# Mamba layer with top-2 mixture of experts and normalised combine

A Trainium2 kernel in raw Bass, and a series of changes to it. Each change is traced through the code, then its result is given.

The kernel runs in four phases: `setup` loads weights and builds constants, `mamba` scans the sequence in 8 blocks of 512 tokens and routes token rows to experts, `experts` processes 71 slots of 128 rows, and `combine` adds two expert outputs per token to the residual and normalises. Each phase opens a block with one instruction stream per engine that it uses, and inside a block every cross-engine order is an explicit semaphore count. Recurrence rows, expert weights and output blocks rotate through small rings such as `S_RING`, `W_RING` and the 8 slots of `combine`. Before a ring slot is reused, the writer waits for a count that is raised after the last read of that slot. Tables made at the end of `mamba` tell the expert phase which expert and which rows each slot holds.

## The inputs

The reference program's inputs, by name, type and shape:

~~~text
L0_attn_x: float32 [4, 1024, 256]
L0_attn_W_in: float32 [1024, 256]
L0_attn_conv_w: float32 [512, 1, 4]
L0_attn_conv_b: float32 [512]
L0_attn_W_x: float32 [33, 512]
L0_attn_W_dt: float32 [512, 1]
L0_attn_b_dt: float32 [512]
L0_attn_A_log: float32 [16]
L0_attn_D: float32 [512]
L0_attn_W_out: float32 [256, 512]
L0_ffn_router_w: float32 [8, 256]
L0_ffn_expert_w1: float32 [8, 1024, 256]
L0_ffn_expert_b1: float32 [8, 1024]
L0_ffn_expert_w2: float32 [8, 256, 1024]
L0_ffn_expert_b2: float32 [8, 256]
~~~

## The kernel

This version passes the check below. Parts that the changes do not touch are left out, as marked.

~~~python
from contextlib import ExitStack
import numpy as np
import concourse.bass as bass
from concourse import mybir
ALU = mybir.AluOpType
ACT = mybir.ActivationFunctionType
AXX = mybir.AxisListType.X
F32 = mybir.dt.float32
I32 = mybir.dt.int32
U32 = mybir.dt.uint32
F32R = mybir.dt.float32r
P = 128
SEQS, SEQ, DIM = 4, 1024, 256
INNER, STATE, TAPS = 512, 16, 4
FF, EXPERTS, TOPK = 1024, 8, 2
TOKENS = SEQS * SEQ
T = 512
BLOCKS = TOKENS // T
KC = DIM // P
EC = INNER // P
TT = T // P
ROW = DIM + 4
REGION = TOKENS + P
SLOTS = TOKENS * TOPK // P + EXPERTS - 1
TRASH = TOKENS * TOPK
EPS = 1e-5
S_RING = 4
P_RING = 3
B_RING = 3
C_RING = 2
C_LAG = 2
DA_RING = 3
PIECES, PW = 16, 256
W_LOADS = 4
W_RING = 3
Y_RING = 4
X_RING = 4
OWN_INPUTS = 1
def hold(eng, held):
    eng.sem_inc(held, 1)
def setup(nc, d, t):
    with ExitStack() as ctx:
        loaded = ctx.enter_context(nc.semaphore("setup_loaded"))
        pool_done = ctx.enter_context(nc.semaphore("setup_pool"))
        exp_done = ctx.enter_context(nc.semaphore("setup_exp"))
        dve_done = ctx.enter_context(nc.semaphore("setup_dve"))
        block = ctx.enter_context(nc.Block())
        loads = [(t.w_in, d.w_in.rearrange("(k p) n -> p k n", p=P)),
                 (t.conv_w, d.conv_w), (t.conv_b, d.conv_b),
                 (t.w_x, d.w_x.rearrange("(c p) n -> p c n", p=P)),
                 (t.w_dt, d.w_dt), (t.dt_col, d.dt_col), (t.b_dt, d.b_dt),
                 (t.neg_a, d.a_log.partition_broadcast(P)),
                 (t.d_col, d.d_skip),
                 (t.w_out, d.w_out.rearrange("(c p) n -> p c n", p=P)),
                 (t.router, d.router.rearrange("(k p) n -> p k n", p=P)),
                 (t.x_t[:, 0], d.x_t[0])]
        @block.sync
        def _(sp):
            for dst, src in loads:
                sp.dma_start(dst[:], src).then_inc(loaded, 16)
        @block.gpsimd
        def _(pool):
            nc.gpsimd.memset(t.ident[:], 0.0).then_inc(pool_done, 1)
            nc.gpsimd.memset(t.before[:], 1.0).then_inc(pool_done, 1)
            nc.gpsimd.memset(t.ones[:], 1.0).then_inc(pool_done, 1)
            nc.gpsimd.memset(t.minus_half[:], -0.5).then_inc(pool_done, 1)
            nc.gpsimd.iota(t.iota_e[:], pattern=[[1, EXPERTS]], base=0, channel_multiplier=0).then_inc(pool_done, 1)
            nc.gpsimd.iota(t.iota_t[:], pattern=[[2 * P, TT]], base=0, channel_multiplier=2).then_inc(pool_done, 1)
            pool.wait_ge(pool_done, 6)
            nc.gpsimd.affine_select(out=t.ident[:], in_=t.ident[:], compare_op=ALU.not_equal, fill=1.0, base=0,
                                    pattern=[[-1, P]], channel_multiplier=1).then_inc(pool_done, 1)
            nc.gpsimd.affine_select(out=t.before[:], in_=t.before[:], compare_op=ALU.is_gt, fill=0.0, base=0,
                                    pattern=[[1, P]], channel_multiplier=-1).then_inc(pool_done, 1)
        @block.scalar
        def _(act):
            act.wait_ge(loaded, 16 * len(loads))
            nc.scalar.activation(t.neg_a[:], t.neg_a[:], ACT.Exp).then_inc(exp_done, 1)
            act.wait_ge(pool_done, 8)
            for c in range(EC):
                nc.scalar.activation(t.w_xdt[:, c, :], t.ones[:], ACT.Identity, scale=t.dt_col[:, c:c + 1])\
                    .then_inc(exp_done, 1)
            act.wait_ge(exp_done, 1 + EC)
        @block.vector
        def _(dve):
            nc.vector.memset(t.zeros[:], 0.0)
            nc.vector.memset(t.base[:], 0.0)
            dve.wait_ge(pool_done, 8)
            nc.vector.tensor_copy(t.iota_ef[:], t.iota_e[:])
            nc.vector.tensor_copy(t.token2[:], t.iota_t[:])
            dve.wait_ge(loaded, 16 * len(loads))
            for c in range(EC):
                nc.vector.tensor_scalar(t.diag_d[:, c, :], t.ident[:], t.d_col[:, c:c + 1], None, ALU.mult)
            dve.wait_ge(exp_done, 1)
            nc.vector.tensor_scalar(t.neg_a[:], t.neg_a[:], -1.0, None, ALU.mult)
            nc.vector.memset(t.xp[:, :, T:T + TAPS - 1], 0.0).then_inc(dve_done, 1)
            dve.wait_ge(dve_done, 1)
def mamba(nc, d, t):
    with ExitStack() as ctx:
        def sb(name, shape, dt=F32):
            return ctx.enter_context(nc.sbuf_tensor(name, shape, dt))
        def ps(name, shape):
            return ctx.enter_context(nc.psum_tensor(name, shape, F32))
        def sem(name):
            return ctx.enter_context(nc.semaphore(name))
        x_t = t.x_t
        x_tok = sb("x_tok", [P, TT, DIM])
        xc = sb("xc", [P, 2, EC, T])
        dt = sb("dt", [P, 2, EC, T])
        u = sb("u", [P, 2, EC, T])
        ssm = sb("ssm", [2 * STATE, T])
        cut = [0]
        def view(*shape):
            size = int(np.prod(shape))
            at, cut[0] = cut[0], cut[0] + size
            assert cut[0] <= t.arena.shape[1]
            names = "abcd"[:len(shape)]
            return t.arena[:, at:at + size].rearrange(
                f"p ({' '.join(names)}) -> p {' '.join(names)}", **dict(zip(names, shape)))
        scan = view(S_RING, EC, T + 1)
# ... lines 120 to 130 left out
        stats = sb("stats", [P, TT, 6])
        mv = sb("mv", [P, TT, 2])
        var = sb("var", [P, 2 * TT])
        rstd = sb("rstd", [P, TT])
        shift = sb("shift", [P, TT])
# ... lines 136 to 147 left out
        MAX_J = TOKENS // P
# ... lines 149 to 154 left out
        over = view(EXPERTS, MAX_J)
        n_slots = view(EXPERTS)
        ends = view(EXPERTS)
        passed = view(SLOTS, EXPERTS)
# ... lines 159 to 228 left out
        def earlier(i, n, k):
            return (i, n - k) if n >= k else (i - 1, n - k + STATE)
        def slot_before(i, n, ring):
            return (i, n - ring) if n >= ring else (i - 1, max(m for m in range(STATE) if m % ring == n))
        def known_past(i):
            return not isinstance(i, int) or i >= 0
# ... lines 235 to 241 left out
        def wait_hc(eng, i, n):
            if known_past(i):
                eng.wait_ge(hc_done, STATE * i + n + 1)
        def wait_past(eng, s, per, i, n):
            if known_past(i):
                eng.wait_ge(s, per * i + n)
        def wait_slot(eng, s, i, n, ring):
            a, b = slot_before(i, n, ring)
            wait_past(eng, s, STATE, a, b + 1)
        def wait_row(eng, loaded, i, n):
            ring = len(loaded)
            a_block = len(range(n % ring, STATE, ring))
            eng.wait_ge(loaded[n % ring], 16 * a_block * i + 16 * (n // ring + 1))
        def steps(eng, step):
            step(-1, 1, False, True, False, False)
# ... lines 257 to 266 left out
        def store_tails(eng, experts):
            eng.wait_ge(tails_known, 1)
            for e in experts:
                row = eng.value_load(t.tail_at[0:1, e:e + 1], min_val=0, max_val=EXPERTS * REGION)
                eng.dma_start(d.rows[bass.ds(row, P), :], tail_row[:]).then_inc(tails_stored, 16)
        @block.sync
        def _(sp):
            def step(i, half, scans, front, back, place):
                f, r, fp, rp = i + 1, i - 1, 1 - half, 1 - half
                if front and not (isinstance(f, int) and f == 0):
                    wait_past(sp, sum_done, STATE, f - 2, KC * EC + 2)
                    hold(sp, held_sp)
                    sp.dma_start(x_t[:, fp], d.x_t[f]).then_inc(xt_loaded[fp], 16)
                if back:
                    wait_past(sp, pre_done, TT, r - 1, TT)
                    hold(sp, held_sp)
                    sp.dma_start(x_tok[:], d.x_tok[r]).then_inc(xtok_loaded, 16)
                def load_b(n):
                    if n == 0:
                        sp.wait_ge(bc_stored, 16 * i + 16)
                        hold(sp, held_sp)
                    wait_dbx(sp, *slot_before(i, n, B_RING))
                    hold(sp, held_sp)
                    sp.dma_start(b_row[:, n % B_RING], d.bc[i, n, :].partition_broadcast(P))\
                        .then_inc(b_loaded[n % B_RING], 16)
                def load_c(i, n):
                    wait_hc(sp, *earlier(i, n, C_RING))
                    hold(sp, held_sp)
                    sp.dma_start(c_row[:, n % C_RING], d.bc[i, STATE + n, :].partition_broadcast(P))\
                        .then_inc(c_loaded[n % C_RING], 16)
                for n in range(STATE):
                    if back and n < C_LAG:
                        load_c(i - 1, n - C_LAG + STATE)
                    if scans:
                        if n >= C_LAG:
                            load_c(i, n - C_LAG)
                        load_b(n)
            sp.sem_inc(xt_loaded[0], 16)
            steps(sp, step)
            sp.wait_ge(sum_done, STATE * BLOCKS)
            for k in range(2):
                sp.wait_ge(parts_stored[k], 16 * PIECES // 2)
            for m in range(W_LOADS):
                lo, hi = m * PIECES // W_LOADS, (m + 1) * PIECES // W_LOADS
                sp.dma_start(t.w[:, 0, lo:hi].rearrange("p q h n -> p q (h n)"),
                             d.parts[0, lo:hi].rearrange("q p h n -> p q (h n)")).then_inc(first_loaded, 16)
            store_tails(sp, range(0, EXPERTS // 2))
            sp.dma_start(d.rows[EXPERTS * REGION:EXPERTS * REGION + P, :], tail_row[:]).then_inc(tails_stored, 16)
            sp.wait_ge(first_loaded, 16 * W_LOADS)
            sp.wait_ge(tails_stored, 16 * (EXPERTS + 1))
# ... lines 317 to 435 left out
        def _(act):
            def step(i, half, scans, front, back, place):
                f, r, fp, par = i + 1, i - 1, 1 - half, half
                def halo():
                    wait_past(act, tap_done, (TAPS - 1) * EC, f - 1, (TAPS - 1) * EC)
                    wait_past(act, dt_done, 1, f - 1, 1)
                    src = t.xp[:, :, T:T + TAPS - 1] if fp == 1 else t.zeros[:, :, 0:TAPS - 1]
                    nc.scalar.copy(t.xp[:, :, 0:TAPS - 1], src).then_inc(halo_done, 1)
# ... lines 444 to 452 left out
                def silu():
                    act.wait_ge(tap_done, (TAPS - 1) * EC * (f + 1))
                    nc.scalar.activation(xc[:, fp], xc[:, fp], ACT.Silu).then_inc(silu_done, 1)
# ... lines 456 to 462 left out
                def normed():
                    act.wait_ge(rstd_done, 2 * (r + 1))
                    for j in range(TT):
                        nc.scalar.activation(xrow[:, 1 - half, j, 0:DIM], xrow[:, 1 - half, j, 0:DIM], ACT.Identity,
                                             bias=shift[:, j:j + 1], scale=rstd[:, j:j + 1]).then_inc(x1_done, 1)
                def store_x1():
                    act.wait_ge(x1_done, TT * r + TT)
                    hold(act, held_act)
                    act.dma_start(d.x1[r], xrow[:, 1 - half, :, 0:DIM]).then_inc(x1_stored[1 - half], 16)
                def z_parts(c):
                    act.wait_ge(z_done, f + 1)
                    if c == 0:
                        wait_past(act, decay_done, STATE, f - 2, STATE)
                    nc.scalar.activation(t.xp[:, c, 0:T], in_ps[:, 0, :], ACT.Abs,
                                         bias=t.b_dt[:, c:c + 1], scale=t.w_dt[:, c:c + 1]).then_inc(z_read, 1)
                    nc.scalar.activation(dt[:, fp, c, :], in_ps[:, 0, :], ACT.Relu,
                                         bias=t.b_dt[:, c:c + 1], scale=t.w_dt[:, c:c + 1]).then_inc(z_read, 1)
                def soft_tail():
                    act.wait_ge(z_read, 2 * EC * (f + 1))
                    nc.scalar.activation(t.xp[:, :, 0:T], t.xp[:, :, 0:T], ACT.Exp, scale=-1.0).then_inc(ln_done, 1)
                    act.wait_ge(ln_done, 2 * f + 1)
                    nc.scalar.activation(t.xp[:, :, 0:T], t.xp[:, :, 0:T], ACT.Ln, bias=t.ones[:, 0:1])\
                        .then_inc(ln_done, 1)
# ... lines 486 to 492 left out
                def carry_out(n):
                    act.wait_ge(scan_done, STATE * i + n + 1)
                    nc.scalar.copy(carry[:, n, :].unsqueeze(2), scan[:, n % S_RING, :, T:T + 1])\
                        .then_inc(carried_out, 1)
                def decays(n):
                    if n == 0:
                        act.wait_ge(dt_done, i + 1)
                    wait_slot(act, scan_done, i, n, DA_RING)
                    nc.scalar.activation(decay[:, n % DA_RING, :, 1:], dt[:, par], ACT.Exp,
                                         scale=t.neg_a[:, n:n + 1]).then_inc(decay_done, 1)
                def y_silu():
                    act.wait_ge(sum_done, STATE * (r + 1))
                    wait_past(act, outproj_done, 2, r - 1, 2)
                    nc.scalar.activation(ys[:], y_ps[:], ACT.Silu).then_inc(ys_done, 1)
# ... lines 507 to 512 left out
                def router_exp():
                    act.wait_ge(shifted, i - 1)
                    nc.scalar.activation(ex[:], ex[:], ACT.Exp).then_inc(ex_done, 1)
# ... lines 516 to 585 left out
        LINKS = 11
        PLACE_LINKS = 6
        @block.vector
        def _(dve):
            def step(i, half, scans, front, back, place):
# ... lines 591 to 601 left out
                def step_sizes():
# ... lines 603 to 605 left out
                    wait_dbx(dve, f - 2, STATE - 1)
                    nc.vector.tensor_tensor(u[:, fp], dt[:, fp], xc[:, fp], ALU.mult).then_inc(u_done, 1)
                def dbx(n):
                    wait_row(dve, b_loaded, i, n)
# ... lines 610 to 621 left out
                def recurrence(n):
# ... lines 623 to 626 left out
                    nc.vector.tensor_tensor_scan(line, decay[:, n % DA_RING].rearrange("p c t -> p (c t)"), line,
                                                 0.0, ALU.mult, ALU.add).then_inc(scan_done, 1)
                def residual(j):
                    dve.wait_ge(outproj_done, 2 * r + j // 2 + 1)
# ... lines 631 to 638 left out
                def moments(j):
                    dve.wait_ge(pre_done, TT * r + j + 1)
                    nc.vector.bn_stats(stats[:, j, :], xrow[:, rp, j, 0:DIM]).then_inc(stats_done, 1)
                def variance():
                    dve.wait_ge(stats_done, TT * (r + 1))
                    wait_past(dve, x1_done, TT, r - 1, TT)
                    hold(dve, held_dve)
# ... lines 646 to 649 left out
                    nc.vector.tensor_scalar(var[:, TT:], mv[:, :, 0], -1.0, None, ALU.mult)
                    nc.vector.tensor_scalar(var[:, 0:TT], mv[:, :, 1], EPS, None, ALU.add).then_inc(norm_chain, 1)
                links, placed = [0], [0]
                def link(ins):
                    links[0] += 1
                    ins.then_inc(route, 1)
                    dve.wait_ge(route, LINKS * (i - 2) + links[0])
                def place_link(ins):
                    placed[0] += 1
                    ins.then_inc(place_chain, 1)
                    dve.wait_ge(place_chain, PLACE_LINKS * (i - 2) + placed[0])
                def router_shift():
# ... lines 662 to 696 left out
                def router_place():
# ... lines 698 to 703 left out
                    for k in range(TOPK):
                        place_link(nc.vector.tensor_tensor(onehot[:, :, k, :], onehot[:, :, k, :], rank[:], ALU.mult))
                    place_link(nc.vector.tensor_reduce(rk[:], onehot[:], AXX, ALU.add))
                    place_link(nc.vector.scalar_tensor_tensor(out=rk[:], in0=ek[:], scalar=float(REGION), in1=rk[:],
                                                        op0=ALU.mult, op1=ALU.add))
                    nc.vector.tensor_copy(pos[:, par], rk[:])
                    nc.vector.tensor_copy(xrow[:, par, :, DIM:DIM + 2], wk[:, :, 0:1].broadcast_to([P, TT, 2]))
# ... lines 711 to 713 left out
                    nc.vector.tensor_copy(xrow[:, par, :, DIM + 1], ek[:, :, 0])
                    nc.vector.tensor_scalar(t.token2[:], t.token2[:], float(TOPK * T), None, ALU.add)\
                        .then_inc(pos_done, 1)
                    dve.wait_ge(pos_done, i - 1)
                    assert placed[0] == PLACE_LINKS, placed
                for n in range(STATE):
                    if scans:
# ... lines 721 to 723 left out
                        if n >= 1:
                            hc(n - 1)
                    if place and n == 3:
                        router_shift()
                    if front:
                        if 4 <= n <= 7:
                            for k in range(1, TAPS):
                                tap(n - 4, k)
                    if back and (n == 5 or n == 9):
                        for j in range(2) if n == 5 else range(2, TT):
                            residual(j)
                        for j in range(2) if n == 5 else range(2, TT):
                            moments(j)
                    if place and n == 8:
                        router_top()
                    if back:
                        if n == 10:
                            variance()
                    if place and n == 13:
                        router_place()
                    if front and n == 14:
                        step_sizes()
                if scans:
                    hc(STATE - 1)
            def tables():
                links = [0]
                def link(ins):
                    links[0] += 1
                    ins.then_inc(chain, 1)
                    dve.wait_ge(chain, links[0])
                dve.wait_ge(made, 4)
                dve.wait_ge(sum_done, STATE * BLOCKS)
                link(nc.vector.tensor_copy(tail_f[:], tail_i[:]))
                link(nc.vector.memset(tail_row[:], 0.0))
                link(nc.vector.memset(tail_row[:, DIM + 1:DIM + 2], -1.0))
                link(nc.vector.tensor_copy(tail_row[:, DIM + 3:DIM + 4], pad_i[:]))
                link(nc.vector.tensor_tensor(tail_f[:], tail_f[:], t.base[:], ALU.add))
                nc.vector.tensor_copy(t.tail_at[:], tail_f[:]).then_inc(tails_known, 1)
                link(nc.vector.tensor_copy(thresholds[:], thresholds_i[:]))
                link(nc.vector.tensor_copy(t.slot_f[:], slot_i[:]))
                link(nc.vector.tensor_tensor(over[:], t.base[:].unsqueeze(2).broadcast_to([P, EXPERTS, MAX_J]),
                                             thresholds[:].unsqueeze(1).broadcast_to([P, EXPERTS, MAX_J]), ALU.is_gt))
                link(nc.vector.tensor_reduce(n_slots[:], over[:], AXX, ALU.add))
                link(nc.vector.tensor_scalar(n_slots[:], n_slots[:], 1.0, None, ALU.max))
                link(nc.vector.tensor_tensor_scan(ends[:], t.ones[:, 0:EXPERTS], n_slots[:], 0.0, ALU.mult, ALU.add))
                link(nc.vector.tensor_tensor(passed[:], t.slot_f[:].unsqueeze(2).broadcast_to([P, SLOTS, EXPERTS]),
                                             ends[:].unsqueeze(1).broadcast_to([P, SLOTS, EXPERTS]), ALU.is_ge))
                link(nc.vector.tensor_reduce(t.slot_e[:], passed[:], AXX, ALU.add))
                link(nc.vector.tensor_tensor(passed[:], passed[:],
                                             n_slots[:].unsqueeze(1).broadcast_to([P, SLOTS, EXPERTS]), ALU.mult))
                link(nc.vector.tensor_reduce(slot_start[:], passed[:], AXX, ALU.add))
                link(nc.vector.tensor_scalar(slot_valid[:], t.slot_e[:], float(EXPERTS), None, ALU.is_lt))
                link(nc.vector.tensor_tensor(slot_start[:], t.slot_f[:], slot_start[:], ALU.subtract))
                link(nc.vector.tensor_scalar(slot_start[:], slot_start[:], float(P), None, ALU.mult))
                link(nc.vector.scalar_tensor_tensor(out=slot_start[:], in0=t.slot_e[:], scalar=float(REGION),
                                                    in1=slot_start[:], op0=ALU.mult, op1=ALU.add))
                link(nc.vector.tensor_tensor(slot_start[:], slot_start[:], slot_valid[:], ALU.mult))
                link(nc.vector.tensor_scalar(t.slot_e[:], t.slot_e[:], float(EXPERTS - 1), None, ALU.min))
                link(nc.vector.tensor_scalar(slot_valid[:], slot_valid[:], -float(EXPERTS * REGION),
                                             float(EXPERTS * REGION), ALU.mult, ALU.add))
                link(nc.vector.tensor_tensor(slot_start[:], slot_start[:], slot_valid[:], ALU.add))
                link(nc.vector.tensor_scalar(t.slot_f[:], t.slot_f[:], float(P), None, ALU.mult))
                link(nc.vector.tensor_copy(t.slot_ei[:], t.slot_e[:]))
                link(nc.vector.tensor_scalar(t.ends_i[:], ends[:], 1.0, None, ALU.add))
                link(nc.vector.tensor_copy(t.slot_row[:], slot_start[:]))
            nc.vector.memset(member[:, TT, :], 0.0)
# ... lines 790 to 795 left out
        def _(pool):
            def step(i, half, scans, front, back, place):
                f, r, par, rp = i + 1, i - 1, half, 1 - half
                def dbx(n):
# ... lines 800 to 803 left out
                    nc.gpsimd.tensor_tensor(scan[:, n % S_RING, :, 1:], u[:, par],
                                            b_row[:, n % B_RING:n % B_RING + 1, :].broadcast_to([P, EC, T]), ALU.mult)\
                        .then_inc(dbx_pool, 1)
                def rstds():
                    pool.wait_ge(norm_chain, 2 * r + 2)
                    nc.gpsimd.tensor_tensor(rstd[:], var[:, 0:TT], t.minus_half[:], ALU.pow).then_inc(rstd_done, 1)
                    pool.wait_ge(rstd_done, 2 * r + 1)
                    nc.gpsimd.tensor_tensor(shift[:], var[:, TT:], rstd[:], ALU.mult).then_inc(rstd_done, 1)
                def low_part(a, n):
                    pool.wait_ge(high_done, PIECES * a + n + 1)
                    nc.gpsimd.tensor_tensor(parts[:, n % 2, 1].bitcast(F32R), raw[:, n % 2], parts[:, n % 2, 0],
                                            ALU.subtract).then_inc(low_done, 1)
                def send_rows(b, k, j):
# ... lines 817 to 820 left out
                    for c in range(TOPK):
                        pool.indirect_dma_start(
                            out=d.rows, out_offset=bass.IndirectOffsetOnAxis(ap=pos[:, k, j, c:c + 1], axis=0),
                            in_=xrow[:, k, j, :], in_offset=None)\
                            .then_inc((early_sent if j < TT // 2 else late_sent)[k], 16)
                def sent(sems, free):
                    pool.wait_ge(sems[rp], 4 * TT * TOPK * (i - 3 - rp) + 8 * TT * TOPK)
                    pool.sem_inc(free, 1)
# ... lines 829 to 855 left out
            for j in range(2, TT):
                for c in range(TOPK):
                    pool.indirect_dma_start(
                        out=d.rows, out_offset=bass.IndirectOffsetOnAxis(ap=pos[:, 1, j, c:c + 1], axis=0),
                        in_=xrow[:, 1, j, :], in_offset=None).then_inc(late_sent[1], 16)
            for k in range(2):
                pool.wait_ge(early_sent[k], 8 * TT * TOPK * BLOCKS // 2)
                pool.wait_ge(late_sent[k], 8 * TT * TOPK * BLOCKS // 2)
def experts(nc, d, t):
    with ExitStack() as ctx:
        def sb(name, shape, dt=F32):
            return ctx.enter_context(nc.sbuf_tensor(name, shape, dt))
        def ps(name, shape):
            return ctx.enter_context(nc.psum_tensor(name, shape, F32))
        def sem(name):
            return ctx.enter_context(nc.semaphore(name))
        b1 = sb("b1", [P, EXPERTS, FF])
        b2 = sb("b2", [P, EXPERTS, DIM])
        FC = FF // P
# ... lines 875 to 908 left out
        HALF = FF // 2
        PRODUCTS = ((0, 0), (0, 1), (1, 0))
        def wait_x(eng, s, k):
            eng.wait_ge(x_loaded[k], (16 // X_RING) * (s - k) + 16)
        @block.sync
        def _(sp):
            def load_expert(e):
                sp.dma_start(b1[:, e], d.b1[e].partition_broadcast(P)).then_inc(w_loaded[e], 16)
                sp.dma_start(b2[:, e], d.b2[e].partition_broadcast(P)).then_inc(w_loaded[e], 16)
                loads = W_LOADS if e > 0 else 0
                for m in range(loads):
                    lo, hi = m * PIECES // W_LOADS, (m + 1) * PIECES // W_LOADS
                    sp.wait_ge(w_loaded[e], 16 * (m + 2))
                    sp.dma_start(t.w[:, e % W_RING, lo:hi].rearrange("p q h n -> p q (h n)"),
                                 d.parts[e, lo:hi].rearrange("q p h n -> p q (h n)")).then_inc(w_loaded[e], 16)
                sp.wait_ge(w_loaded[e], 16 * (loads + 2))
                sp.sem_inc(w_ready, 1)
            load_expert(0)
            for k in range(X_RING):
                sp.wait_ge(x_loaded[k], 16)
            for e in range(1, W_RING):
                load_expert(e)
            for b in range(BLOCKS):
                sp.dma_start(t.x1[:, b], d.x1[b]).then_inc(x1_loaded, 16)
                sp.wait_ge(x1_loaded, 16 * (b + 1))
            for e in range(W_RING, EXPERTS):
                end = sp.value_load(t.ends_i[0:1, e - W_RING:e - W_RING + 1], min_val=1, max_val=SLOTS + 1)
                sp.wait_ge(y_ps_done, end)
                hold(sp, held_sp)
                load_expert(e)
        @block.gpsimd
        def _(pool):
            pool.sem_inc(y_free, Y_RING)
            def load_x(s, k):
                if not isinstance(s, int) or s >= X_RING:
                    pool.wait_ge(xt_done, s - (X_RING - 1))
                    pool.wait_ge(tag_chain, 4 * (s - X_RING) + 4)
                    hold(pool, held_pool)
                row = pool.value_load(t.slot_row[0:1, bass.ds(s, 1)], min_val=0, max_val=EXPERTS * REGION)
                pool.dma_start(xg[:, k], d.rows[bass.ds(row, P), :]).then_inc(x_loaded[k], 16)
            for s in range(X_RING):
                load_x(s, s)
            def send(s, k):
                if not isinstance(s, int) or s >= Y_RING:
                    pool.wait_ge(y_sent[k], (16 // Y_RING) * (s - k))
                    pool.sem_inc(y_free, 1)
                pool.wait_ge(y_done, s + 1)
                hold(pool, held_pool)
                pool.indirect_dma_start(out=d.y, out_offset=bass.IndirectOffsetOnAxis(ap=dest[:, k:k + 1], axis=0),
                                        in_=y[:, k, :], in_offset=None).then_inc(y_sent[k], 16)
            for s in range(X_RING):
                send(s, s % Y_RING)
                load_x(s + X_RING, s)
            with nc.Fori(1, SLOTS // X_RING - 1, engines=(pool.engine,), hint_back_edge=True) as q:
                for m in range(X_RING):
                    send(X_RING * q + m, m % Y_RING)
                    load_x(X_RING * q + (m + X_RING), m)
            for s in range(X_RING * (SLOTS // X_RING - 1), SLOTS):
                send(s, s % Y_RING)
                if s + X_RING < SLOTS:
                    load_x(s + X_RING, s % X_RING)
            for k in range(Y_RING):
                pool.wait_ge(y_sent[k], 16 * len(range(k, SLOTS, Y_RING)))
        @block.scalar
        def _(act):
            def read_xt(s, k):
                act.wait_ge(xt_done, s + 1)
                if not isinstance(s, int) or s >= 2:
                    act.wait_ge(h_ps_done, 2 * (s - 1))
                nc.scalar.copy(xg_t[:, k, 0].rearrange("p k q -> p (k q)"), xt_ps[:, 0:KC * P]).then_inc(x_high, 1)
            def gelu(s):
                for g in range(2):
                    act.wait_ge(ht_ps_done, 2 * s + g + 1)
                    if g == 0 and (not isinstance(s, int) or s >= 1):
                        act.wait_ge(y_ps_done, s + 1)
                    lo, hi = g * FC // 2, (g + 1) * FC // 2
                    nc.scalar.activation(h_t[:, lo:hi, :], ht_ps[:, lo:hi, :], ACT.Gelu).then_inc(gelu_done, 1)
                    act.wait_ge(gelu_done, 2 * s + g + 1)
                    nc.scalar.copy(h_parts[:, 0, lo:hi, :], h_t[:, lo:hi, :]).then_inc(h_high, 1)
            read_xt(0, 0)
            read_xt(1, 1)
            gelu(0)
            read_xt(2, 0)
            with nc.Fori(0, SLOTS // 2 - 2, engines=(act.engine,), hint_back_edge=True) as q:
                gelu(2 * q + 1)
                read_xt(2 * q + 3, 1)
                gelu(2 * q + 2)
                read_xt(2 * q + 4, 0)
            for s in range(2 * (SLOTS // 2) - 3, SLOTS):
                gelu(s)
                if s + 2 < SLOTS:
                    read_xt(s + 2, s % 2)
        @block.tensor
        def _(pe):
# ... lines 1003 to 1009 left out
            def expert_of(s):
                return pe.value_load(t.slot_ei[0:1, bass.ds(s, 1)], min_val=0, max_val=EXPERTS - 1)
            def up(s, k, e, after=None):
                pe.wait_ge(w_ready, e + 1)
                pe.wait_ge(x_low, s + 1)
# ... lines 1015 to 1073 left out
        def _(dve):
# ... lines 1075 to 1093 left out
            def expert_of(s):
                return dve.value_load(t.slot_ei[0:1, bass.ds(s, 1)], min_val=0, max_val=EXPERTS - 1)
            def bias_h(s, e):
                for g in range(2):
                    dve.wait_ge(h_ps_done, 2 * s + g + 1)
                    if not isinstance(s, int) or s >= 1:
                        dve.wait_ge(ht_ps_done, 2 * s - 1 + g)
                    nc.vector.tensor_tensor(h[:, g * HALF:(g + 1) * HALF], h_ps[:, g, :],
                                            b1[:, bass.ds(e, 1), g * HALF:(g + 1) * HALF].squeeze(1),
                                            ALU.add).then_inc(h_done, 1)
            def x_rest(s, k):
                dve.wait_ge(x_high, s + 1)
                nc.vector.tensor_tensor(xg_t[:, k, 1].rearrange("p k q -> p (k q)"), xt_ps[:, 0:KC * P],
                                        xg_t[:, k, 0].rearrange("p k q -> p (k q)").bitcast(F32), ALU.subtract)\
                    .then_inc(x_low, 1)
# ... lines 1109 to 1114 left out
            def bias_y(s, k, e):
# ... lines 1116 to 1119 left out
                dve.wait_ge(tag_chain, 4 * s + 4)
                nc.vector.tensor_scalar(y[:, k, :], y[:, k, :], tags[:, k, 3:4], None, ALU.mult)\
                    .then_inc(y_done, 1)
            dve.sem_inc(y_biased, 1)
# ... lines 1124 to 1138 left out
            slot(1, 1)
            with nc.Fori(0, (SLOTS - 4) // X_RING, engines=(dve.engine,), hint_back_edge=True) as q:
                for m in range(X_RING):
                    slot(X_RING * q + (2 + m), (2 + m) % X_RING)
            for s in range(2 + (SLOTS - 4) // X_RING * X_RING, SLOTS):
                slot(s, s % X_RING, turn=(s + 2 < SLOTS), first=(s + 1 < SLOTS))
def combine(nc, d, t):
    with ExitStack() as ctx:
        G = 2
        N = TOKENS // P // G
        B = 8
        ye = ctx.enter_context(nc.sbuf_tensor("c_y", [P, B, G, TOPK, DIM], F32))
        o = ctx.enter_context(nc.sbuf_tensor("c_o", [P, B, G, DIM], F32))
        stats = ctx.enter_context(nc.sbuf_tensor("c_stats", [P, G, 6], F32))
        mv = ctx.enter_context(nc.sbuf_tensor("c_mv", [P, G, 2], F32))
        var = ctx.enter_context(nc.sbuf_tensor("c_var", [P, B, 2, G], F32))
        rstd = ctx.enter_context(nc.sbuf_tensor("c_rstd", [P, B, 2, G], F32))
        sem = lambda name: ctx.enter_context(nc.semaphore(name))
        loaded = [sem(f"c_loaded{k}") for k in range(B)]
        stored = [sem(f"c_stored{k}") for k in range(B)]
        added = sem("c_added")
        chain = sem("c_chain")
        rstd_done = sem("c_rstd_done")
        o_done = sem("c_o_done")
        block = ctx.enter_context(nc.Block())
        y_v = d.y[0:TRASH, :].rearrange("(i p k) n -> p i k n", p=P, k=TOPK)
        o_v = d.out.rearrange("(i p) n -> p i n", p=P)
        @block.sync
        def _(sp):
            for m in range(N):
                if m >= B:
                    sp.wait_ge(added, m - B + 1)
                sp.dma_start(ye[:, m % B], y_v[:, G * m:G * m + G]).then_inc(loaded[m % B], 16)
        @block.gpsimd
        def _(pool):
            def add(m):
                pool.wait_ge(loaded[m % B], 16 * (m // B + 1))
                if m >= B:
                    pool.wait_ge(stored[m % B], 16 * (m // B))
                nc.gpsimd.tensor_tensor(o[:, m % B], ye[:, m % B, :, 0, :], ye[:, m % B, :, 1, :], ALU.add)\
                    .then_inc(added, 1)
            def rstds(m):
                b = m % B
                pool.wait_ge(chain, 5 * m + 5)
                nc.gpsimd.tensor_tensor(rstd[:, b, 0], var[:, b, 0], t.minus_half[:, 0:G], ALU.pow)\
                    .then_inc(rstd_done, 1)
                pool.wait_ge(rstd_done, 2 * m + 1)
                nc.gpsimd.tensor_tensor(rstd[:, b, 1], var[:, b, 1], rstd[:, b, 0], ALU.mult)\
                    .then_inc(rstd_done, 1)
            add(0)
            add(1)
            for m in range(N):
                if m + 2 < N:
                    add(m + 2)
                rstds(m)
        @block.vector
        def _(dve):
            for m in range(N):
                b = m % B
                links = [5 * m]
                def link(ins):
                    links[0] += 1
                    ins.then_inc(chain, 1)
                    dve.wait_ge(chain, links[0])
                dve.wait_ge(added, m + 1)
                blk, j = divmod(G * m, TT)
                link(nc.vector.tensor_tensor(o[:, b], o[:, b], t.x1[:, blk, j:j + G, :], ALU.add))
                for g in range(G):
                    last = nc.vector.bn_stats(stats[:, g, :], o[:, b, g, :])
                link(last)
                for g in range(G):
                    last = nc.vector.bn_aggr(mv[:, g, :], stats[:, g, :])
                link(last)
                if m >= B:
                    dve.wait_ge(rstd_done, 2 * (m - B) + 2)
                nc.vector.tensor_scalar(var[:, b, 1], mv[:, :, 0], -1.0, None, ALU.mult).then_inc(chain, 1)
                nc.vector.tensor_scalar(var[:, b, 0], mv[:, :, 1], EPS, None, ALU.add).then_inc(chain, 1)
        @block.scalar
        def _(act):
            for m in range(N):
                b = m % B
                act.wait_ge(rstd_done, 2 * m + 2)
                for g in range(G):
                    nc.scalar.activation(o[:, b, g, :], o[:, b, g, :], ACT.Identity, bias=rstd[:, b, 1, g:g + 1],
                                         scale=rstd[:, b, 0, g:g + 1]).then_inc(o_done, 1)
                act.wait_ge(o_done, 2 * m + 2)
                act.dma_start(o_v[:, G * m:G * m + G, :], o[:, b]).then_inc(stored[b], 16)
            for k in range(B):
                act.wait_ge(stored[k], 16 * len(range(k, N, B)))
class Names:
    pass
def build(nc, d):
    assert EXPERTS == BLOCKS and PIECES == STATE and PW == DIM
    d.bc = nc.dram_tensor("bc_rows", [BLOCKS, 2 * STATE, T], F32, kind="Internal").ap()
    d.parts = nc.dram_tensor("weight_parts", [EXPERTS, PIECES, P, 2, PW], F32, kind="Internal").ap()
    d.x1 = nc.dram_tensor("x1_rows", [BLOCKS, P, TT, DIM], F32, kind="Internal").ap()
    d.rows = nc.dram_tensor("expert_rows", [EXPERTS * REGION + P, ROW], F32, kind="Internal").ap()
    d.y = nc.dram_tensor("expert_out", [TRASH + SLOTS * P, DIM], F32, kind="Internal").ap()
    t = Names()
    with ExitStack() as ctx:
        def sb(name, shape, dt=F32):
            return ctx.enter_context(nc.sbuf_tensor(name, shape, dt))
        t.ident = sb("ident", [P, P])
        t.before = sb("before", [P, P])
        t.ones = sb("ones", [P, P])
        t.minus_half = sb("minus_half", [P, TT])
        t.iota_e = sb("iota_e", [P, EXPERTS], I32)
# ... lines 1246 to 1255 left out
        weights = W_RING * PIECES * 2 * PW
        t.arena = sb("arena", [P, max(weights, (S_RING + DA_RING) * EC * (T + 1) + (P_RING * EC + B_RING + C_RING) * T
                                      + 6 * PW)])
        t.w = t.arena[:, 0:weights].rearrange("p (r q h n) -> p r q h n", r=W_RING, q=PIECES, h=2)
        with ExitStack() as phase:
            def sb(name, shape, dt=F32):
                return phase.enter_context(nc.sbuf_tensor(name, shape, dt))
# ... lines 1263 to 1266 left out
            t.w_dt = sb("w_dt", [P, EC])
            t.w_xdt = sb("w_xdt", [P, EC, P])
            t.dt_col = sb("dt_col", [P, EC])
            t.b_dt = sb("b_dt", [P, EC])
            t.neg_a = sb("neg_a", [P, STATE])
            t.d_col = sb("d_col", [P, EC])
            t.diag_d = sb("diag_d", [P, EC, P])
# ... lines 1274 to 1280 left out
        t.x1 = ctx.enter_context(nc.sbuf_tensor("x1", [P, BLOCKS, TT, DIM], F32))
        experts(nc, d, t)
        combine(nc, d, t)
def kernel(L0_attn_x, L0_attn_W_in, L0_attn_conv_w, L0_attn_conv_b, L0_attn_W_x, L0_attn_W_dt, L0_attn_b_dt,
# ... lines 1285 to 1288 left out
    def lay(a):
        return np.ascontiguousarray(a)
    def columns(a):
        return lay(a.reshape(EC, P, -1).transpose(1, 0, 2))
# ... lines 1293 to 1318 left out
    d.x_t = nc.dram_tensor("in_x_t", arrays["in_x_t"].shape, F32, kind="ExternalInput").ap()
    d.x_tok = nc.dram_tensor("in_x_tok", arrays["in_x_tok"].shape, F32, kind="ExternalInput").ap()
    d.w_in = nc.dram_tensor("in_w_in", arrays["in_w_in"].shape, F32, kind="ExternalInput").ap()
    d.conv_w = nc.dram_tensor("in_conv_w", arrays["in_conv_w"].shape, F32, kind="ExternalInput").ap()
    d.conv_b = nc.dram_tensor("in_conv_b", arrays["in_conv_b"].shape, F32, kind="ExternalInput").ap()
    d.w_x = nc.dram_tensor("in_w_x", arrays["in_w_x"].shape, F32, kind="ExternalInput").ap()
    d.w_dt = nc.dram_tensor("in_w_dt", arrays["in_w_dt"].shape, F32, kind="ExternalInput").ap()
    d.dt_col = nc.dram_tensor("in_dt_col", arrays["in_dt_col"].shape, F32, kind="ExternalInput").ap()
    d.b_dt = nc.dram_tensor("in_b_dt", arrays["in_b_dt"].shape, F32, kind="ExternalInput").ap()
    d.a_log = nc.dram_tensor("in_a_log", arrays["in_a_log"].shape, F32, kind="ExternalInput").ap()
    d.d_skip = nc.dram_tensor("in_d_skip", arrays["in_d_skip"].shape, F32, kind="ExternalInput").ap()
    d.w_out = nc.dram_tensor("in_w_out", arrays["in_w_out"].shape, F32, kind="ExternalInput").ap()
    d.router = nc.dram_tensor("in_router", arrays["in_router"].shape, F32, kind="ExternalInput").ap()
    d.pieces = nc.dram_tensor("in_pieces", arrays["in_pieces"].shape, F32, kind="ExternalInput").ap()
    d.b1 = nc.dram_tensor("in_b1", arrays["in_b1"].shape, F32, kind="ExternalInput").ap()
    d.b2 = nc.dram_tensor("in_b2", arrays["in_b2"].shape, F32, kind="ExternalInput").ap()
    d.out = nc.dram_tensor("out_0", (TOKENS, DIM), F32, kind="ExternalOutput").ap()
# ... lines 1336 to 1339 left out
~~~

## The check

Each version is built for the chip and then run in the instruction-level simulator with its race detector on. The run must end, and the outputs must be finite and agree with the reference within bounds. A version can fail by a data race (a PSUM bank conflict among them), a semaphore race, a deadlock, NaN or inf, wrong values, a read of memory that it has not written, or a refusal by the build. The simulator fills memory that was never written with NaN and refuses most reads of bytes that still belong to an earlier tile.

## Change 1, to the kernel above

~~~diff
--- before.py
+++ after.py
@@ -75,11 +75,6 @@
         def _(act):
             act.wait_ge(loaded, 16 * len(loads))
             nc.scalar.activation(t.neg_a[:], t.neg_a[:], ACT.Exp).then_inc(exp_done, 1)
-            act.wait_ge(pool_done, 8)
-            for c in range(EC):
-                nc.scalar.activation(t.w_xdt[:, c, :], t.ones[:], ACT.Identity, scale=t.dt_col[:, c:c + 1])\
-                    .then_inc(exp_done, 1)
-            act.wait_ge(exp_done, 1 + EC)
         @block.vector
         def _(dve):
             nc.vector.memset(t.zeros[:], 0.0)
@@ -87,11 +82,11 @@
             dve.wait_ge(pool_done, 8)
             nc.vector.tensor_copy(t.iota_ef[:], t.iota_e[:])
             nc.vector.tensor_copy(t.token2[:], t.iota_t[:])
-            dve.wait_ge(loaded, 16 * len(loads))
+            dve.wait_ge(exp_done, 1)
+            nc.vector.tensor_scalar(t.neg_a[:], t.neg_a[:], -1.0, None, ALU.mult)
             for c in range(EC):
                 nc.vector.tensor_scalar(t.diag_d[:, c, :], t.ident[:], t.d_col[:, c:c + 1], None, ALU.mult)
-            dve.wait_ge(exp_done, 1)
-            nc.vector.tensor_scalar(t.neg_a[:], t.neg_a[:], -1.0, None, ALU.mult)
+                nc.vector.tensor_scalar(t.w_xdt[:, c, :], t.ones[:], t.dt_col[:, c:c + 1], None, ALU.mult)
             nc.vector.memset(t.xp[:, :, T:T + TAPS - 1], 0.0).then_inc(dve_done, 1)
             dve.wait_ge(dve_done, 1)
 def mamba(nc, d, t):
@@ -1157,17 +1152,23 @@
         loaded = [sem(f"c_loaded{k}") for k in range(B)]
         stored = [sem(f"c_stored{k}") for k in range(B)]
         added = sem("c_added")
-        chain = sem("c_chain")
+        own_added = sem("c_own_added")
+        x_added = sem("c_x_added")
+        stats_done = sem("c_stats_done")
+        mv_done = sem("c_mv_done")
+        var_done = sem("c_var_done")
         rstd_done = sem("c_rstd_done")
         o_done = sem("c_o_done")
         block = ctx.enter_context(nc.Block())
+        def own(m):
+            return m % 4 == 2
         y_v = d.y[0:TRASH, :].rearrange("(i p k) n -> p i k n", p=P, k=TOPK)
         o_v = d.out.rearrange("(i p) n -> p i n", p=P)
         @block.sync
         def _(sp):
             for m in range(N):
                 if m >= B:
-                    sp.wait_ge(added, m - B + 1)
+                    sp.wait_ge(x_added, m - B + 1)
                 sp.dma_start(ye[:, m % B], y_v[:, G * m:G * m + G]).then_inc(loaded[m % B], 16)
         @block.gpsimd
         def _(pool):
@@ -1179,7 +1180,7 @@
                     .then_inc(added, 1)
             def rstds(m):
                 b = m % B
-                pool.wait_ge(chain, 5 * m + 5)
+                pool.wait_ge(var_done, 2 * m + 2)
                 nc.gpsimd.tensor_tensor(rstd[:, b, 0], var[:, b, 0], t.minus_half[:, 0:G], ALU.pow)\
                     .then_inc(rstd_done, 1)
                 pool.wait_ge(rstd_done, 2 * m + 1)
@@ -1193,26 +1194,37 @@
                 rstds(m)
         @block.vector
         def _(dve):
+            def sum_up(m):
+                b = m % B
+                if own(m):
+                    dve.wait_ge(loaded[b], 16 * (m // B + 1))
+                    if m >= B:
+                        dve.wait_ge(stored[b], 16 * (m // B))
+                    nc.vector.tensor_tensor(o[:, b], ye[:, b, :, 0, :], ye[:, b, :, 1, :], ALU.add)\
+                        .then_inc(own_added, 1)
+                    dve.wait_ge(own_added, m // 4 + 1)
+                else:
+                    dve.wait_ge(added, sum(not own(k) for k in range(m + 1)))
+                blk, j = divmod(G * m, TT)
+                nc.vector.tensor_tensor(o[:, b], o[:, b], t.x1[:, blk, j:j + G, :], ALU.add).then_inc(x_added, 1)
+            sum_up(0)
             for m in range(N):
                 b = m % B
-                links = [5 * m]
-                def link(ins):
-                    links[0] += 1
-                    ins.then_inc(chain, 1)
-                    dve.wait_ge(chain, links[0])
-                dve.wait_ge(added, m + 1)
-                blk, j = divmod(G * m, TT)
-                link(nc.vector.tensor_tensor(o[:, b], o[:, b], t.x1[:, blk, j:j + G, :], ALU.add))
+                if m + 1 < N:
+                    sum_up(m + 1)
+                dve.wait_ge(x_added, m + 1)
                 for g in range(G):
                     last = nc.vector.bn_stats(stats[:, g, :], o[:, b, g, :])
-                link(last)
+                last.then_inc(stats_done, 1)
+                dve.wait_ge(stats_done, m + 1)
                 for g in range(G):
                     last = nc.vector.bn_aggr(mv[:, g, :], stats[:, g, :])
-                link(last)
+                last.then_inc(mv_done, 1)
+                dve.wait_ge(mv_done, m + 1)
                 if m >= B:
                     dve.wait_ge(rstd_done, 2 * (m - B) + 2)
-                nc.vector.tensor_scalar(var[:, b, 1], mv[:, :, 0], -1.0, None, ALU.mult).then_inc(chain, 1)
-                nc.vector.tensor_scalar(var[:, b, 0], mv[:, :, 1], EPS, None, ALU.add).then_inc(chain, 1)
+                nc.vector.tensor_scalar(var[:, b, 1], mv[:, :, 0], -1.0, None, ALU.mult).then_inc(var_done, 1)
+                nc.vector.tensor_scalar(var[:, b, 0], mv[:, :, 1], EPS, None, ALU.add).then_inc(var_done, 1)
         @block.scalar
         def _(act):
             for m in range(N):
~~~

The change moves the `w_xdt` fill to the vector engine, adds `sum_up` with an `own` branch to `combine`, and makes `sp` wait on `x_added`. Two things are to be checked: whether `x_added` covers every read of a `ye` slot before its reload, and whether each block of `o` is summed from `ye` by exactly one engine, with `added` counted to match.

`sp` reloads slot m % 8 once `x_added` reaches m - 7. The vector engine raises `x_added` once per block, after a wait on `own_added` or `added`, and this orders its own reads of `ye`. Pool's loop still reads `if m + 2 < N:`, so pool also reads `ye[:, 2]` for block 2, while `sum_up(2)` waits on `loaded[2]` and `own_added` only. Pool's read is thus outside the wait at m = 10. That is a fault, but it can be met only after `sum_up(2)` has raised `x_added` to 3.

Pool issues `add(0)`, `add(1)` and then `add(2)`, which writes `o[:, 2]` once `loaded[2]` is 16. `sum_up(2)` writes the same `o[:, 2]` behind the same `loaded[2]` count. Until then the vector engine has waited for `added` to reach 2, which covers `add(0)` and `add(1)` alone. The two writes of `o[:, 2]` are unordered, a data race.

The count is wrong too: `sum_up(3)` asks for 3, which `add(2)` supplies instead of `add(3)`. It comes later in the vector stream.

Verdict: it fails with a data race.

Result: the version failed with a data race.

~~~text
RaceCondition: Single-core race (core 0)
WRITE(c_o) without proper synchronization with prior op WRITE(c_o) which is Pool instruction #490, but this WRITE is only synchronized with Pool instructions through #489.
Prior Instruction I-11350 :  PL TensorTensor wait:S[c_loaded2]>=16 out=[dt.float32@c_o_set+1024:[[4096, 128], [1, 512]]] in=[dt.float32@c_y_set+2048:[[8192, 128], [512, 2], [1, 256]], dt.float32@c_y_set+2304:[[8192, 128], [512, 2], [1, 256]]] op=AluOpType.add  update:S[c_added]++1
Current Instruction I-11465 : DVE TensorTensor wait:S[c_loaded2]>=16 out=[dt.float32@c_o_set+1024:[[4096, 128], [1, 512]]] in=[dt.float32@c_y_set+2048:[[8192, 128], [512, 2], [1, 256]], dt.float32@c_y_set+2304:[[8192, 128], [512, 2], [1, 256]]] op=AluOpType.add  update:S[c_own_added]++1
~~~

## Change 2, to the kernel above

~~~diff
--- before.py
+++ after.py
@@ -87,11 +87,11 @@
             dve.wait_ge(pool_done, 8)
             nc.vector.tensor_copy(t.iota_ef[:], t.iota_e[:])
             nc.vector.tensor_copy(t.token2[:], t.iota_t[:])
-            dve.wait_ge(loaded, 16 * len(loads))
+            dve.wait_ge(exp_done, 1)
+            nc.vector.tensor_scalar(t.neg_a[:], t.neg_a[:], -1.0, None, ALU.mult)
             for c in range(EC):
                 nc.vector.tensor_scalar(t.diag_d[:, c, :], t.ident[:], t.d_col[:, c:c + 1], None, ALU.mult)
-            dve.wait_ge(exp_done, 1)
-            nc.vector.tensor_scalar(t.neg_a[:], t.neg_a[:], -1.0, None, ALU.mult)
+                nc.vector.tensor_scalar(t.w_xdt[:, c, :], t.ones[:], t.dt_col[:, c:c + 1], None, ALU.mult)
             nc.vector.memset(t.xp[:, :, T:T + TAPS - 1], 0.0).then_inc(dve_done, 1)
             dve.wait_ge(dve_done, 1)
 def mamba(nc, d, t):
~~~

In `setup`, the change has the vector engine wait on `exp_done` in place of `loaded`, negate `neg_a` first, and write `w_xdt` in the loop that fills `diag_d`. Two things are to be checked: whether the `exp_done` wait covers the loads of `d_col` and `dt_col`, and whether all writes of `w_xdt` in `setup` are ordered with one another.

The 12 entries of `loads` each add 16 to `loaded`, and the scalar engine waits for 192 before its `Exp`. The four `Identity` activations that also raise `exp_done` follow `Exp` on the scalar queue, which the Trainium skill's page "PSUM — Partial Sum Buffer" calls strict FIFO. Count 1 is therefore `Exp`, and it stands behind every load, `d_col` and `dt_col` included.

The scalar stream still runs `nc.scalar.activation(t.w_xdt[:, c, :], t.ones[:], ACT.Identity, scale=t.dt_col[:, c:c + 1])` for c = 0 to 3, raising `exp_done` to 2 through 5. The vector loop now writes the same four `t.w_xdt[:, c, :]` pieces. The last wait before that loop is `dve.wait_ge(exp_done, 1)`, which covers `Exp` and none of the four fills. `act.wait_ge(exp_done, 1 + EC)` holds back the scalar stream alone.

At c = 0 both engines write `w_xdt` with no order between them, a data race. Both form ones times the same column; the race detector still refuses the pair.

Verdict: it fails with a data race.

Result: the version failed with a data race.

~~~text
RaceCondition: Single-core race (core 0)
WRITE(w_xdt) without proper synchronization with prior op WRITE(w_xdt) which is Activation instruction #2, but this WRITE is only synchronized with Activation instructions through #1.
Prior Instruction I-82 : ACT Activation wait:S[setup_pool]>=8 out=[dt.float32@w_xdt_set:[[512, 128], [1, 128]]] in=[dt.float32@ones_set:[[128, 128], [1, 128]], 0, dt.float32@dt_col_set:[[4, 128], [1, 1]], 0] func=ActivationFunctionType.Identity  update:S[setup_exp]++1
[cut]
~~~

## Change 3, to the kernel above

~~~diff
--- before.py
+++ after.py
@@ -75,11 +75,6 @@
         def _(act):
             act.wait_ge(loaded, 16 * len(loads))
             nc.scalar.activation(t.neg_a[:], t.neg_a[:], ACT.Exp).then_inc(exp_done, 1)
-            act.wait_ge(pool_done, 8)
-            for c in range(EC):
-                nc.scalar.activation(t.w_xdt[:, c, :], t.ones[:], ACT.Identity, scale=t.dt_col[:, c:c + 1])\
-                    .then_inc(exp_done, 1)
-            act.wait_ge(exp_done, 1 + EC)
         @block.vector
         def _(dve):
             nc.vector.memset(t.zeros[:], 0.0)
@@ -87,11 +82,11 @@
             dve.wait_ge(pool_done, 8)
             nc.vector.tensor_copy(t.iota_ef[:], t.iota_e[:])
             nc.vector.tensor_copy(t.token2[:], t.iota_t[:])
-            dve.wait_ge(loaded, 16 * len(loads))
+            dve.wait_ge(exp_done, 1)
+            nc.vector.tensor_scalar(t.neg_a[:], t.neg_a[:], -1.0, None, ALU.mult)
             for c in range(EC):
                 nc.vector.tensor_scalar(t.diag_d[:, c, :], t.ident[:], t.d_col[:, c:c + 1], None, ALU.mult)
-            dve.wait_ge(exp_done, 1)
-            nc.vector.tensor_scalar(t.neg_a[:], t.neg_a[:], -1.0, None, ALU.mult)
+                nc.vector.tensor_scalar(t.w_xdt[:, c, :], t.ones[:], t.dt_col[:, c:c + 1], None, ALU.mult)
             nc.vector.memset(t.xp[:, :, T:T + TAPS - 1], 0.0).then_inc(dve_done, 1)
             dve.wait_ge(dve_done, 1)
 def mamba(nc, d, t):
~~~

The change moves the fill of `w_xdt` from the scalar engine to the vector engine's `diag_d` loop, which now follows a wait on `exp_done` in place of `loaded`. Two things are to be checked: whether `exp_done` reaching 1 implies that `d_col` and `dt_col` have landed, and whether `w_xdt` is complete before `mamba` reads it, given the waits that end `setup`.

`sp` issues the 12 entries of `loads`, each adding 16 to `loaded`. The scalar stream is now one wait and one instruction: `act.wait_ge(loaded, 16 * len(loads))`, which needs all 192, then the `Exp` that raises `exp_done`. The vector engine's `dve.wait_ge(exp_done, 1)` is therefore behind every load, and `d_col` and `dt_col` have landed. The same wait orders the in-place negation of `neg_a` after `Exp`. `ident` and `ones` come from pool, whose 8 increments are all awaited by `dve.wait_ge(pool_done, 8)`.

The loop writes `t.w_xdt[:, c, :]` for c = 0 to 3, which is all `EC` pieces of 128 columns, each ones times one column of `dt_col`. No scalar write of `w_xdt` remains to collide with it. The `memset` of `t.xp` follows on the same queue, strict FIFO by the Trainium skill's page "PSUM — Partial Sum Buffer", and `dve.wait_ge(dve_done, 1)` awaits its completion. The vector stream leaves `setup` only after the fills, and `mamba` opens its own block after `setup` closes. `halo` reads `t.zeros`, a vector write of `setup`, across the same boundary in the kernel above, which passes. Both places hold.

Verdict: it passes the check.

Result: the version passed the check.

## Change 4, on top of change 3

~~~diff
--- before.py
+++ after.py
@@ -82,11 +82,11 @@
             dve.wait_ge(pool_done, 8)
             nc.vector.tensor_copy(t.iota_ef[:], t.iota_e[:])
             nc.vector.tensor_copy(t.token2[:], t.iota_t[:])
+            dve.wait_ge(loaded, 16 * len(loads))
+            for c in range(EC):
+                nc.vector.tensor_scalar(t.diag_d[:, c, :], t.ident[:], t.d_col[:, c:c + 1], None, ALU.mult)
             dve.wait_ge(exp_done, 1)
             nc.vector.tensor_scalar(t.neg_a[:], t.neg_a[:], -1.0, None, ALU.mult)
-            for c in range(EC):
-                nc.vector.tensor_scalar(t.diag_d[:, c, :], t.ident[:], t.d_col[:, c:c + 1], None, ALU.mult)
-                nc.vector.tensor_scalar(t.w_xdt[:, c, :], t.ones[:], t.dt_col[:, c:c + 1], None, ALU.mult)
             nc.vector.memset(t.xp[:, :, T:T + TAPS - 1], 0.0).then_inc(dve_done, 1)
             dve.wait_ge(dve_done, 1)
 def mamba(nc, d, t):
~~~

In `setup`, the change restores the vector engine's wait on `loaded`, puts the `diag_d` loop before the `exp_done` wait, and takes the `w_xdt` line out of that loop. Two things are to be checked: whether `neg_a` and `diag_d` are each computed after their inputs are ready, and whether every element of `w_xdt` is written before `mamba` reads it.

The vector stream waits for `pool_done` 8, which covers `ident`, and then for `loaded` at 192, the sum of 12 loads, which covers `d_col`. The `diag_d` loop follows both. `neg_a` is negated after `dve.wait_ge(exp_done, 1)`, so `Exp` has finished on it. Both results are computed from ready inputs.

`t.w_xdt = sb("w_xdt", [P, EC, P])` reserves 4 x 128 fp32 values per partition and writes none of them. The version it starts from filled them with one line in the vector loop, and this change removes that line. `setup` is printed whole. Its `loads` list names `dt_col` but not `w_xdt`; the scalar stream runs only `Exp` on `neg_a`; pool writes `ident`, `before`, `ones`, `minus_half`, `iota_e` and `iota_t`; the vector stream writes `zeros`, `base`, `iota_ef`, `token2`, `diag_d`, `neg_a` and `xp`.

All 512 columns of `w_xdt` are thus untouched when `setup` ends. The matrix that `mamba` reads under that name is memory never written, so the run stops at that read.

Verdict: it reads memory that it has not written, or goes out of bounds.

Result: the version read memory that it had not written, or went out of bounds.

~~~text
RuntimeError: Attempt to read data for sbuf tensor w_xdt (id: 27) accessed memory that's uninitialized
~~~

## Change 5, on top of change 3

~~~diff
--- before.py
+++ after.py
@@ -16,6 +16,7 @@
 TOKENS = SEQS * SEQ
 T = 512
 BLOCKS = TOKENS // T
+HALVES = SEQ // T
 KC = DIM // P
 EC = INNER // P
 TT = T // P
@@ -1152,17 +1153,23 @@
         loaded = [sem(f"c_loaded{k}") for k in range(B)]
         stored = [sem(f"c_stored{k}") for k in range(B)]
         added = sem("c_added")
-        chain = sem("c_chain")
+        own_added = sem("c_own_added")
+        x_added = sem("c_x_added")
+        stats_done = sem("c_stats_done")
+        mv_done = sem("c_mv_done")
+        var_done = sem("c_var_done")
         rstd_done = sem("c_rstd_done")
         o_done = sem("c_o_done")
         block = ctx.enter_context(nc.Block())
+        def own(m):
+            return m % 4 == 2
         y_v = d.y[0:TRASH, :].rearrange("(i p k) n -> p i k n", p=P, k=TOPK)
         o_v = d.out.rearrange("(i p) n -> p i n", p=P)
         @block.sync
         def _(sp):
             for m in range(N):
                 if m >= B:
-                    sp.wait_ge(added, m - B + 1)
+                    sp.wait_ge(x_added, m - B + 1)
                 sp.dma_start(ye[:, m % B], y_v[:, G * m:G * m + G]).then_inc(loaded[m % B], 16)
         @block.gpsimd
         def _(pool):
@@ -1174,7 +1181,7 @@
                     .then_inc(added, 1)
             def rstds(m):
                 b = m % B
-                pool.wait_ge(chain, 5 * m + 5)
+                pool.wait_ge(var_done, 2 * m + 2)
                 nc.gpsimd.tensor_tensor(rstd[:, b, 0], var[:, b, 0], t.minus_half[:, 0:G], ALU.pow)\
                     .then_inc(rstd_done, 1)
                 pool.wait_ge(rstd_done, 2 * m + 1)
@@ -1183,31 +1190,42 @@
             add(0)
             add(1)
             for m in range(N):
-                if m + 2 < N:
+                if m + 2 < N and not own(m + 2):
                     add(m + 2)
                 rstds(m)
         @block.vector
         def _(dve):
+            def sum_up(m):
+                b = m % B
+                if own(m):
+                    dve.wait_ge(loaded[b], 16 * (m // B + 1))
+                    if m >= B:
+                        dve.wait_ge(stored[b], 16 * (m // B))
+                    nc.vector.tensor_tensor(o[:, b], ye[:, b, :, 0, :], ye[:, b, :, 1, :], ALU.add)\
+                        .then_inc(own_added, 1)
+                    dve.wait_ge(own_added, m // 4 + 1)
+                else:
+                    dve.wait_ge(added, sum(not own(k) for k in range(m + 1)))
+                blk, j = divmod(G * m, TT)
+                nc.vector.tensor_tensor(o[:, b], o[:, b], t.x1[:, blk, j:j + G, :], ALU.add).then_inc(x_added, 1)
+            sum_up(0)
             for m in range(N):
                 b = m % B
-                links = [5 * m]
-                def link(ins):
-                    links[0] += 1
-                    ins.then_inc(chain, 1)
-                    dve.wait_ge(chain, links[0])
-                dve.wait_ge(added, m + 1)
-                blk, j = divmod(G * m, TT)
-                link(nc.vector.tensor_tensor(o[:, b], o[:, b], t.x1[:, blk, j:j + G, :], ALU.add))
+                if m + 1 < N:
+                    sum_up(m + 1)
+                dve.wait_ge(x_added, m + 1)
                 for g in range(G):
                     last = nc.vector.bn_stats(stats[:, g, :], o[:, b, g, :])
-                link(last)
+                last.then_inc(stats_done, 1)
+                dve.wait_ge(stats_done, m + 1)
                 for g in range(G):
                     last = nc.vector.bn_aggr(mv[:, g, :], stats[:, g, :])
-                link(last)
+                last.then_inc(mv_done, 1)
+                dve.wait_ge(mv_done, m + 1)
                 if m >= B:
                     dve.wait_ge(rstd_done, 2 * (m - B) + 2)
-                nc.vector.tensor_scalar(var[:, b, 1], mv[:, :, 0], -1.0, None, ALU.mult).then_inc(chain, 1)
-                nc.vector.tensor_scalar(var[:, b, 0], mv[:, :, 1], EPS, None, ALU.add).then_inc(chain, 1)
+                nc.vector.tensor_scalar(var[:, b, 1], mv[:, :, 0], -1.0, None, ALU.mult).then_inc(var_done, 1)
+                nc.vector.tensor_scalar(var[:, b, 0], mv[:, :, 1], EPS, None, ALU.add).then_inc(var_done, 1)
         @block.scalar
         def _(act):
             for m in range(N):
~~~

The change adds a constant `HALVES` and, in `combine`, lets the vector engine sum every fourth block itself, one iteration ahead, with separate semaphores replacing `chain`. Two things are to be checked: whether `x_added` covers every read of a `ye` slot before `sp` reloads it, and whether the `added` and `own_added` counts match the blocks summed, so that no engine waits forever.

`HALVES` has no user in the diff. `sp` reloads slot m % 8 once `x_added` reaches m - 7, the increment of block m - 8. The vector engine raises it once per block, in order on a queue that the Trainium skill's page "PSUM — Partial Sum Buffer" calls strict FIFO. For own block 2 the increment follows `dve.wait_ge(own_added, 1)`, after the vector engine's read of `ye[:, 2]`. For block 3 it follows `added` at 3, pool's read. Every slot read precedes its reload.

Blocks 2, 6, 10 and 14 are own; `m // 4 + 1` asks for 1, 2, 3 and 4, matching four increments. Pool sums the other 12, and block 15 asks for 12. Pool issues `add(k)` after `rstds(k - 3)`, which needs the vector engine's iteration k - 3; the vector engine needs `add(k)` in iteration k - 1. At block 10 it needs `stored[2]` at 16, from block 2's statistics in iteration 2, and a reload released by `x_added` 3. Each wait points to earlier work, so no circle closes. The same `stored[2]` wait precedes `var_done` 22, so `rstds(10)` cannot overwrite `rstd` early.

Verdict: it passes the check.

Result: the version passed the check.
